# A change to a kernel

A Trainium2 kernel in raw Bass. Each change is traced through the code before it is run; then its result is given, and at the end why.

## The inputs

From the reference program:

~~~python
kernel_name = 'mk_macaron_d2_jaxref_r4_62ea2a'
~~~

The reference program's inputs, by name, type and shape:

~~~text
L0_attn_x: float32 [2, 2048, 256]
L0_attn_Wq: float32 [256, 256]
L0_attn_Wk: float32 [256, 256]
L0_attn_Wv: float32 [256, 256]
L0_attn_Wo: float32 [256, 256]
L0_ffn_gate_w: float32 [2, 256]
L0_ffn_w1: float32 [2, 256, 1024]
L0_ffn_b1: float32 [2, 1024]
L0_ffn_w2: float32 [2, 1024, 256]
L0_ffn_b2: float32 [2, 256]
L0_ffn_sw1: float32 [256, 1024]
L0_ffn_sb1: float32 [1024]
L0_ffn_sw2: float32 [1024, 256]
L0_ffn_sb2: float32 [256]
L1_attn_W_qkv: float32 [256, 256]
L1_attn_W_o: float32 [256, 256]
L1_ffn_w_gate: float32 [704, 256]
L1_ffn_w_up: float32 [704, 256]
L1_ffn_w_down: float32 [256, 704]
~~~

## The kernel

This version passes the check below. Parts that the changes do not touch are left out, as marked.

~~~python
import itertools
from contextlib import ExitStack
import concourse.bass as bass
from concourse import mybir
F32 = mybir.dt.float32
F32R = mybir.dt.float32r
BF16 = mybir.dt.bfloat16
I32 = mybir.dt.int32
U32 = mybir.dt.uint32
ALU = mybir.AluOpType
ACT = mybir.ActivationFunctionType
AX = mybir.AxisListType
P = 128
# ... lines 14 to 27 left out
        self.up = (sem, by)
# ... lines 29 to 40 left out
def build_program(nc, A):
    x_in = A["L0_attn_x"]
    nb, L, D = x_in.shape
    T = nb * L // P
    TB = L // P
    KD = D // P
# ... lines 47 to 52 left out
    NH = 16
    DH = D // NH
    GT = 4
    G = T // GT
    GW = GT * P
    HPP = P // DH
    V1 = DH + 1
    VW = 32
    assert D == KD * P and KD == 2 and DH == 16 and L % GW == 0 and NE == 3 and C0 == 8
    with ExitStack() as ctx:
# ... lines 63 to 73 left out
        psum = ctx.enter_context(nc.psum_tensor("psum", [P, 8, 512], F32))
# ... lines 75 to 88 left out
        sc = Chain(ctx.enter_context(nc.semaphore("scalar_own")))
# ... lines 90 to 97 left out
        def normalise(e, t, out):
            return e.tensor_scalar(out, x[:, t, :], mv[:, t, 0:1], rstd[:, t:t + 1], ALU.subtract, ALU.mult)
# ... lines 100 to 210 left out
        def ffn0(tag):
            with ExitStack() as scope:
# ... lines 213 to 239 left out
                XT = ring_of_pairs(scope, f"xT{tag}", [P, KD, GW], 2)
# ... lines 241 to 248 left out
                before = sb(f"before_{tag}", [P, P], BF16, scope)
# ... lines 250 to 276 left out
                xn_ok, xturn, xhi, xlo = (event(n) for n in ("xn", "f0_xturn", "xhi", "f0_xlo"))
# ... lines 278 to 334 left out
                with nc.Block() as block:
# ... lines 336 to 381 left out
                    def _(e):
                        def transposes(p, i):
# ... lines 384 to 386 left out
                            if g is not None:
                                e.wait_ge(*xn_ok(g * GT + 2 * i + 2))
# ... lines 389 to 491 left out
                    def _(e):
                        def evacuate(p, i):
# ... lines 494 to 497 left out
                            e.activation(XT[p % 2][0][:, :, 2 * i * P:2 * (i + 1) * P],
                                         psum[:, 3, :].rearrange("p (k n) -> p k n", k=KD),
                                         ACT.Copy).then_inc(*xhi.up)
# ... lines 501 to 521 left out
                        def split_high(item, dst):
                            e.wait_ge(*raw_there(item))
                            e.activation(dst, raw(item)[:], ACT.Copy).then_inc(*split_hi.up)
                        def stage(k):
                            t = SF * GT + k
                            e.wait_ge(*nmr_ok(t // GT + 1 if tag == "a" else 1))
                            if k == 0:
                                e.wait_ge(*piece_ok(0, 4))
                                e.wait_ge(*piece_ok(0, 5))
                            if k >= GT:
                                e.wait_ge(*stage_out[k % GT](k // GT))
                            e.activation(YO[1][:, k % GT, :], x[:, t, :], ACT.Identity, bias=nmr[:, t:t + 1],
                                         scale=rstd[:, t:t + 1]).then_inc(*staged.up)
                        def normal(g, i):
# ... lines 536 to 541 left out
                            for j in range(2 * i, 2 * i + 2):
                                t = g * GT + j
                                e.activation(XG[p % 2][:, j, :], x[:, t, :], ACT.Identity, bias=nmr[:, t:t + 1],
                                             scale=rstd[:, t:t + 1]).then_inc(*xn_ok.up)
                        e.wait_ge(*turned(1))
                        e.activation(b1[:].rearrange("p e c -> p (e c)"), psum[:, 0, 0:NE * C0], ACT.Copy).then_inc(
# ... lines 548 to 584 left out
                    def _(e):
# ... lines 586 to 627 left out
                        def routes():
# ... lines 629 to 633 left out
                            e.tensor_scalar(q, cut[:, 3:4], float(GW), float(-GW), ALU.mult, ALU.add).then_inc(*dv.up())
                            small(e.tensor_scalar(more, cut[:, 3:4], float(-GW), float(T * P + GW), ALU.mult, ALU.add))
                            e.tensor_scalar(mixed_i[:], row_of, q, None, ALU.add).then_inc(*dv.up())
                            small(e.tensor_scalar(back[:], pos[:], high, more, ALU.is_lt, ALU.mult))
                            small(e.tensor_tensor(back[:], back[:], second[:], ALU.mult))
                            e.tensor_tensor(back_i[:], back[:], pos[:], ALU.add).then_inc(*route_ok.up)
# ... lines 640 to 645 left out
                        def split_low(item, dst, nth):
                            hi, lo = dst
                            e.wait_ge(*split_hi(nth))
# ... lines 649 to 654 left out
                        def others():
# ... lines 656 to 658 left out
                            e.tensor_tensor(other[:, 1, :], psum[:, 3, 0:D], other[:, 1, :], ALU.add).then_inc(*other_ok.up)
                        def finish(p, chosen):
# ... lines 661 to 666 left out
                            for j in range(GT // 2):
                                ps = psum[:, 4 + p % 2 * 2 + j, :]
                                if g is None:
                                    ex = 1 if r == G else chosen[r]
                                    e.tensor_tensor(YO[r % 2][:, 2 * j:2 * j + 2, :], ps.rearrange("p (t d) -> p t d", d=D),
                                                    other[:, ex, :].unsqueeze(1).to_broadcast([P, 2, D]),
                                                    ALU.add).then_inc(*done.up)
                                else:
                                    t = g * GT + 2 * j
                                    pair = x[:, t:t + 2, :].rearrange("p t d -> p (t d)")
                                    e.scalar_tensor_tensor(out=pair, in0=ps, scalar=0.5, in1=pair, op0=ALU.mult,
                                                           op1=ALU.add).then_inc(*done.up)
# ... lines 679 to 682 left out
                        def second_bias(i):
# ... lines 684 to 688 left out
                            else:
                                e.wait_ge(*b2_ok(i))
                                e.tensor_tensor(other[:], both, other[:], ALU.add).then_inc(*b2_ok.up)
                        def add_back(k):
# ... lines 693 to 696 left out
                            e.scalar_tensor_tensor(out=x[:, t, :], in0=YO[k // GT % 2][:, k % GT, :], scalar=0.5,
                                                   in1=x[:, t, :], op0=ALU.mult, op1=ALU.add).then_inc(*added.up)
# ... lines 699 to 767 left out
                    def _(e):
# ... lines 769 to 781 left out
                        def scatter(k):
                            e.wait_ge(*pos_ok(k + 1))
                            for g in groups_of(k):
                                e.wait_ge(*xn_ok(g * GT + GT))
# ... lines 786 to 813 left out
                        e.memset(before[:], 1.0).then_inc(*pl.up())
# ... lines 815 to 860 left out
                xn_ok.close(T)
# ... lines 862 to 897 left out
        def attn0():
            with ExitStack() as scope:
# ... lines 900 to 905 left out
                XN, XT = ring(scope, "axn", [P, D], 2), ring_of_pairs(scope, "axT", [P, D], 2)
                MN, QK = sb("amn", [P, 2, 2 * D], scope=scope), ring(scope, "aqk", [P, 2 * D], 4)
                V, QT = ring(scope, "av", [P, NH * V1 + VW - V1], 4), ring(scope, "aqT", [P, 2 * KD, P], 3)
                QE, AT = ring(scope, "aqe", [P, KD, 2, P], 2), ring(scope, "aat", [P, NH, P], 2)
                ST, DN = ring(scope, "ast", [P, KD, HPP, VW], 2), ring(scope, "adn", [P, 2, NH], 2)
# ... lines 911 to 914 left out
                gu = sb("gu_raw", [P, 2, C1, D], scope=scope)
                guq = ring(scope, "gu_q", [P, D], 2)
                dn = sb("dn_raw", [P, KD, H1], scope=scope)
# ... lines 918 to 923 stand in the diff
                w_turn, w_hi, w_lo, wq_sum, wq_ok = (event(f"a0_{n}") for n in ("w_turn", "w_hi", "w_lo", "wq_sum", "wq"))
                pool_ok, ones_ok = event("a0_masks"), event("a0_ones")
                xn_ok, xhi, proj, min_ok, exp_ok = (event(n) for n in ("xn", "xhi", "a0_proj", "a0_min", "a0_exp"))
                v_ok, qk_ok, qkturn, qt_ok, qe_ok = (event(f"a0_{n}") for n in ("v", "qk", "qkturn", "qt", "qe"))
                sc_ok, st_ok, kv_ok, po_ok = (event(f"a0_{n}") for n in ("sc", "st", "kv", "po"))
                at_vec, at_act, at_pool, pmask_ok = (event(f"a0_{n}") for n in ("at_vec", "at_act", "at_pool", "pmask"))
                os_ok, oturn, ao_ok, aohi, out_ok = (event(f"a0_{n}") for n in ("os", "oturn", "ao", "aohi", "out"))
                u_ok, misc_in, misc_free = event("a0_u"), event("a0_misc_in"), event("a0_misc_free")
# ... lines 932 to 953 left out
                misc_use = {}
                for n in range(T + 8):
                    if 0 <= n - 1 < T:
                        misc_use["x", n - 1] = len(misc_use)
                    for second in (False, True):
                        if second and 0 <= n - 7 < T:
                            misc_use["o", n - 7] = len(misc_use)
                        i = weights_at(n, second)
                        if i is not None and turned_at(i):
                            misc_use["w", i] = len(misc_use)
                def four(at, q):
                    return at.rearrange("p (k r i) n -> p k r i n", k=KD, r=NH // 4)[:, :, q]
                def stage(n, lag):
                    return 0 <= n - lag < T
                with nc.Block() as block:
# ... lines 969 to 984 left out
                    def _(e):
# ... lines 986 to 991 left out
                        def spare(key):
                            if misc_use[key]:
                                e.wait_ge(*misc_free(misc_use[key]))
# ... lines 995 to 1000 left out
                        def weights(n, second):
                            i = weights_at(n, second)
                            if i is None or not turned_at(i):
                                return
                            kind, a, c = turned_at(i)
                            rows = P if c < C1 - 1 else R1
                            if kind == "plain":
                                spare(("w", i))
                                e.wait_ge(*w_in[a](3))
                                turn_raw(misc, WRAW[a]).then_inc(*misc_in.up)
                            if kind == "chunk":
                                j = a * C1 + c
                                e.wait_ge(*wq_ok(j + 1))
                                spare(("w", i))
                                for k in range(KD):
                                    m = e.transpose(misc[:, k * P:k * P + rows],
                                                    guq[j % 2][0:rows, k * P:(k + 1) * P], ident[0:rows, 0:rows])
                                m.then_inc(*misc_in.up)
                            if kind == "down":
                                e.wait_ge(*wq_ok(2 * C1 + a + 1))
                                spare(("w", i))
                                e.transpose(misc[0:rows, 0:P], dnq[:, c * P:c * P + rows],
                                            ident[:]).then_inc(*misc_in.up)
                        def divide_turn(t):
                            e.wait_ge(*os_ok(t + 1))
                            e.wait_ge(*qt_ok(min(t + 3, T)))
                            if t + 2 >= T:
                                e.wait_ge(*ao_ok(t))
                            for q in range(NH // 4):
                                m = e.transpose(pqt[:, q * P:(q + 1) * P], OS[t % 2][:, q * P:(q + 1) * P], ident[:])
                            m.then_inc(*oturn.up)
                        def x_turn(t):
                            e.wait_ge(*xn_ok(t + 1))
                            spare(("x", t))
                            for k in range(KD):
                                m = e.transpose(misc[:, k * P:(k + 1) * P], XN[t % 2][:, k * P:(k + 1) * P], ident[:])
                            m.then_inc(*misc_in.up)
                        def output(t):
                            e.wait_ge(*misc_free(misc_use["o", t] + 1))
                            e.wait_ge(*v_ok(min(t + 6, T)))
                            if t + 5 >= T:
                                e.wait_ge(*u_ok(t))
                            split_product(pv[:, 0:D], AOT[t % 2], [w[:] for w in wo0T]).then_inc(*out_ok.up)
# ... lines 1044 to 1057 stand in the diff
                                r0 = h % 4 * VW
                                m = e.matmul(po[r0:r0 + VW, h // 4 * P:(h // 4 + 1) * P], v[:, h * V1:h * V1 + VW],
                                             at[:, h, :], start=False, stop=(h // 4 == NH // 4 - 1),
                                             skip_group_check=True, tile_position=(0, r0))
                            m.then_inc(*po_ok.up)
                        def running_sum(t):
                            for k in range(KD):
                                m = e.matmul(kv[:, k, :], QK[t % 4][:, D + k * P:D + (k + 1) * P],
                                             V[t % 4][:, k * HPP * V1:(k + 1) * HPP * V1],
                                             start=(t % TB == 0 and k == 0), stop=(t % TB == TB - 1),
                                             skip_group_check=True)
# ... lines 1069 to 1102 stand in the diff
                            elif t:
                                e.wait_ge(*v_ok(t))
                            split_product(pv[:, 0:D], xt, [w[:, :, 2 * D:3 * D] for w in wqkv0T]).then_inc(*proj.up)
                        e.wait_ge(*ident_ok(1))
                        for i in range(4):
# ... lines 1108 to 1110 left out
                            turn_raw(pat[i % 2], WRAW[i % 2]).then_inc(*w_turn.up)
                        for n in range(T + 8):
                            if stage(n, 6):
                                divide_turn(n - 6)
                            if stage(n, 1):
# ... lines 1116 to 1121 stand in the diff
                            if stage(n, 5):
                                running_sum(n - 5)
                            if stage(n, 3):
                                qk_turn(n - 3)
                            if stage(n, 7):
                                t = n - 7
                                e.wait_ge(*ao_ok(t + 1))
                                spare(("o", t))
                                for k in range(KD):
# ... lines 1131 to 1143 stand in the diff
                            e.wait_ge(*misc_in(misc_use[key] + 1))
                        def weights(n, second):
                            i = weights_at(n, second)
                            if i is None or not turned_at(i):
                                return
                            kind, a, c = turned_at(i)
                            rows = P if c < C1 - 1 else R1
                            psk = misc.rearrange("p (k n) -> p k n", k=KD)
                            if kind == "plain":
                                turned(("w", i))
                                e.activation((wqkv1T, wo1T)[a][:], psk, ACT.Copy).then_inc(*misc_free.up)
                            if kind == "chunk":
                                turned(("w", i))
                                e.activation((wgT, wuT)[a][:, :, c * P:c * P + rows],
                                             misc[:, 0:KD * P].rearrange("p (k n) -> p k n", k=KD)[:, :, 0:rows],
                                             ACT.Copy).then_inc(*misc_free.up)
                            if kind == "down":
# ... lines 1161 to 1173 stand in the diff
                        for i in range(4):
                            out = wqkv0T[0][:, :, i * D:(i + 1) * D] if i < 3 else wo0T[0][:]
                            e.wait_ge(*w_turn(i + 1))
                            e.activation(out, pat[i % 2].rearrange("p (k n) -> p k n", k=KD),
                                         ACT.Copy).then_inc(*w_hi.up)
                        e.wait_ge(*ones_ok(1))
                        for n in range(T + 8):
                            if stage(n, 1):
                                t = n - 1
                                turned(("x", t))
# ... lines 1184 to 1189 stand in the diff
                                if t >= 2:
                                    e.wait_ge(*oturn(t - 1))
                                e.activation(OS[t % 2][:], po, ACT.Copy).then_inc(*os_ok.up)
                            weights(n, False)
                            if stage(n, 3):
# ... lines 1195 to 1198 left out
                                e.activation(QT[t % 3][:], pqt.rearrange("p (j n) -> p j n", n=P),
                                             ACT.Copy).then_inc(*qt_ok.up)
                            if stage(n, 7):
                                t = n - 7
                                turned(("o", t))
# ... lines 1204 to 1223 stand in the diff
                        def weights(n, second):
                            i = weights_at(n, second)
                            if i is None or not quantised_at(i):
                                return
                            a, c = quantised_at(i)
                            rows = P if c < C1 - 1 or a == 2 else R1
                            if a < 2:
                                e.wait_ge(*gu_in[a](2))
                                if a or c:
                                    e.wait_ge(*wq_ok(a * C1 + c))
                                q = Quantise(gu[0:rows, a, c, :], D, rows, qtmp, guq[c % 2][0:rows], wq_sum, wq_ok)
                            else:
                                e.wait_ge(*dn_in(1))
                                e.wait_ge(*wq_ok(CH + c))
                                q = Quantise(dn[:, c, :], H1, P, qtmp, dnq[:], wq_sum, wq_ok)
                            for step in range(7):
                                q.vector(e, step)
                        def divide(t):
                            pov, dnm = pqt.rearrange("p (h e) -> p h e", h=NH), DN[t % 2]
                            e.wait_ge(*oturn(t + 1))
                            e.tensor_scalar(dnm[:, 0, :], pov[:, :, DH], CLIP, None, ALU.max).then_inc(*dv.up())
                            e.wait_ge(*dv.now())
                            e.reciprocal(dnm[:, 1, :], dnm[:, 0, :]).then_inc(*dv.up())
                            e.wait_ge(*dv.now())
                            if t >= 2:
                                e.wait_ge(*misc_in(misc_use["o", t - 2] + 1))
                            e.tensor_tensor(AO[t % 2][:].rearrange("p (h e) -> p h e", h=NH), pov[:, :, 0:DH],
                                            dnm[:, 1, :].unsqueeze(2).to_broadcast([P, NH, DH]),
                                            ALU.mult).then_inc(*ao_ok.up)
                        def before(t):
                            st = ST[t % 2]
                            if t >= 2:
                                e.wait_ge(*po_ok(t - 1))
                            if t % TB == 0:
                                if t:
                                    e.wait_ge(*kv_ok(t))
                                e.memset(st[:], 0.0).then_inc(*st_ok.up)
                                return
                            e.wait_ge(*kv_ok(t))
# ... lines 1263 to 1274 stand in the diff
                            e.memset(v[:, NH * V1:], 0.0)
                            e.memset(v[:, 0:NH * V1].rearrange("p (h e) -> p h e", e=V1)[:, :, DH:V1], 1.0)
                        for st in ST:
# ... lines 1278 to 1281 left out
                        for i in range(4):
                            hi, lo = ([w[:, :, i * D:(i + 1) * D] for w in wqkv0T] if i < 3 else [w[:] for w in wo0T])
                            e.wait_ge(*w_hi(i + 1))
                            e.tensor_tensor(lo, pat[i % 2].rearrange("p (k n) -> p k n", k=KD), hi.bitcast(F32),
                                            ALU.subtract).then_inc(*w_lo.up)
                        e.wait_ge(*pool_ok(1))
                        e.tensor_reduce(pmask[:], hmask[:].rearrange("p (a i) n -> p i n a", i=2), AX.X,
                                        ALU.max).then_inc(*pmask_ok.up)
# ... lines 1290 to 1314 stand in the diff
                                e.wait_ge(*aohi(t + 1))
                                e.tensor_tensor(lo[:], misc[:, 0:D], hi[:].bitcast(F32),
# ... lines 1317 to 1340 stand in the diff
                            i = weights_at(n, second)
                            if i is None or not quantised_at(i - 1):
                                return
                            a, c = quantised_at(i - 1)
                            rows = P if c < C1 - 1 or a == 2 else R1
                            if a < 2:
                                j = a * C1 + c
                                e.wait_ge(*wq_sum(j + 1))
                                if j >= 2:
                                    e.wait_ge(*misc_in(misc_use["w", 7 + 2 * (j - 2)] + 1))
                                Quantise(gu[0:rows, a, c, :], D, rows, qtmp, guq[c % 2][0:rows], wq_sum, wq_ok).gpsimd(e)
                            else:
                                e.wait_ge(*wq_sum(CH + c + 1))
# ... lines 1354 to 1362 stand in the diff
                        e.wait_ge(*pl.now())
                        e.affine_select(out=causal[:], in_=one[:, 0:P], compare_op=ALU.is_ge, fill=0.0, base=0,
                                        pattern=[[1, P]], channel_multiplier=-1)
                        e.affine_select(out=hmask[:], in_=one[:].rearrange("p (h n) -> p h n", h=HPP),
                                        compare_op=ALU.is_ge, fill=0.0, base=0, pattern=[[-DH, HPP], [0, P]],
                                        channel_multiplier=1).then_inc(*pl.up())
                        e.wait_ge(*pl.now())
                        e.affine_select(out=hmask[:], in_=hmask[:], compare_op=ALU.is_ge, fill=0.0, base=DH - 1,
                                        pattern=[[DH, HPP], [0, P]], channel_multiplier=-1).then_inc(*pool_ok.up)
                        e.wait_ge(*pool_ok(1))
                        e.wait_ge(*pmask_ok(1))
                        for n in range(T + 8):
                            weights(n, False)
                            if stage(n, 3):
# ... lines 1377 to 1391 stand in the diff
                std_ok.close(1)
        def ffn1(tag, store):
            with ExitStack() as scope:
                W1 = C1 * P
                XN, XQ = ring(scope, f"fxn{tag}", [P, D], 2), ring(scope, f"fxq{tag}", [P, D], 4)
                XT, SG = ring_of_pairs(scope, f"fxT{tag}", [P, D], 2), ring(scope, f"fsg{tag}", [P, H1], 2)
# ... lines 1398 to 1407 left out
                pg, pu, px, ph, po = psum[:, 0:2, :], psum[:, 2:4, :], psum[:, 4, :], psum[:, 5:7, :], psum[:, 7, :]
# ... lines 1409 to 1413 left out
                xn_ok, xsum, xq_ok, xturn, xhi = (event(f"f1_{n}") for n in ("xn", "xsum", "xq", "xturn", "xhi"))
# ... lines 1415 to 1422 left out
                def quantise_x(t):
                    return QuantiseMax(XN[t % 2][:], D, P, TMX[t % 2], XQ[t % 4][:], xsum, xq_ok).events(t, xy, xabs)
# ... lines 1425 to 1430 left out
                with nc.Block() as block:
                    @block.tensor
                    def _(e):
# ... lines 1434 to 1472 left out
                        def down_high(t):
                            if t:
                                e.wait_ge(*u_ok(t))
                            for c in range(C1):
                                for i in range(2):
                                    e.matmul(po[:, 0:D], HT[t % 2][0][:, c * P:(c + 1) * P], wd[i][:, c, :],
                                             start=(c == i == 0), stop=False)
                        def down_low(t):
                            e.wait_ge(*hlo(t + 1))
                            for c in range(C1):
                                d = e.matmul(po[:, 0:D], HT[t % 2][1][:, c * P:(c + 1) * P], wd[0][:, c, :], start=False,
# ... lines 1484 to 1518 left out
                    def _(e):
                        def normal(t):
                            if t >= 2:
                                e.wait_ge(*xsum(t - 1))
                            e.activation(XN[t % 2][:], x[:, t, :], ACT.Identity, bias=offset[:, t:t + 1],
                                         scale=rstd[:, t:t + 1]).then_inc(*xn_ok.up)
                        def high_x(t):
# ... lines 1526 to 1528 left out
                            e.activation(XT[t % 2][0][:], px[:, 0:D], ACT.Copy).then_inc(*xhi.up)
                        def low_x(t):
                            e.wait_ge(*xleft(t + 1))
                            e.activation(XT[t % 2][1][:], px[:, 0:D], ACT.Copy).then_inc(*xlo.up)
                        e.wait_ge(*stats_ok(0))
                        std_of(e, 0, T).then_inc(*std_ok.up)
                        e.activation(wg[0][:], wgT[:], ACT.Copy).then_inc(*whi_ok.up)
# ... lines 1536 to 1541 left out
                        e.activation(wu[0][:], wuT[:], ACT.Copy).then_inc(*whi_ok.up)
                        normal(3)
                        quantise_x(2).scalar(e)
                        e.activation(wd[0][:], wdT[:], ACT.Copy).then_inc(*whi_ok.up)
                        high_x(0)
                        low_x(0)
                        for t in range(T + LAG):
# ... lines 1549 to 1554 left out
                            if t >= LAG:
# ... lines 1556 to 1558 left out
                                e.activation(HT[m % 2][0][:], phf[:, 0:W1], ACT.Copy).then_inc(*hhi.up)
# ... lines 1560 to 1565 left out
                            if t >= LAG:
                                e.wait_ge(*hleft(m + 1))
                                e.activation(HT[m % 2][1][:], phf[:, 0:W1], ACT.Copy).then_inc(*hlo.up)
# ... lines 1569 to 1573 left out
                    def _(e):
                        def residual(t):
                            e.wait_ge(*down_ok(t + 1))
                            e.scalar_tensor_tensor(out=x[:, t, :], in0=po[:, 0:D], scalar=0.5, in1=x[:, t, :],
                                                   op0=ALU.mult, op1=ALU.add).then_inc(*u_ok.up)
# ... lines 1579 to 1581 left out
                        def step_x(t, i):
                            if i == 0:
                                e.wait_ge(*xn_ok(t + 1))
# ... lines 1585 to 1664 left out
        def attn1():
            with ExitStack() as scope:
                NPT = 3
                KR = NPT * DH
                KM = KR + 2
                HALF = 64
# ... lines 1671 to 1685 left out
                XN, XT = ring(scope, "sxn", [P, D], 2), sb("sxT", [P, KD, GW], scope=scope)
# ... lines 1687 to 1699 left out
                po = psum[:, 7, :]
# ... lines 1701 to 1704 left out
                xn_ok, part0 = event("a1_xn"), event("a1_part0")
                mx_ok, fill_ok, ones_in = event("a1_mx"), event("a1_fill"), event("a1_ones_in", 16)
                st_ok, exp_ok, pv_ok, ot_ok = (event(f"a1_{n}") for n in ("st", "exp", "pv", "ot"))
# ... lines 1708 to 1780 left out
                with nc.Block() as block:
                    @block.sync
                    def _(e):
# ... lines 1784 to 1789 left out
                        for what in plan():
# ... lines 1791 to 1797 left out
                            if kind == "stack":
# ... lines 1799 to 1806 left out
                                for dst, which in ((KS[n % 2], KEY), (QS[n % 2], QRY)):
                                    for j, part in enumerate(which):
                                        src = parts[part, g * HG * DH:(g + 1) * HG * DH, b * L:(b + 1) * L].rearrange(
                                            "(r i f) n -> i f r n", i=2, f=DH)[:, :, :, cols]
                                        for i in range(2):
                                            row = HALF * i + j * DH
                                            e.dma_start(dst[row:row + DH, :, cols].bitcast(F32), src[i]).then_inc(*stack_in[n % 2].up)
# ... lines 1814 to 1826 left out
                    def _(e):
# ... lines 1828 to 1831 left out
                        for what in plan():
                            kind, *at = what
                            if kind == "turn":
                                b, t = at
                                n, ps = b * TB + t, bank(what)
                                e.wait_ge(*xn_ok(n + 1))
# ... lines 1838 to 1856 left out
                            if kind == "max":
# ... lines 1858 to 1860 left out
                                rows = slice(HALF * a, HALF * a + KR)
# ... lines 1862 to 1864 left out
                                e.matmul(bank(what), QS[n % 2][rows, pr, q0:q0 + P],
                                         KS[n % 2][rows, pr, jc * GW:(jc + 1) * GW], start=True, stop=True,
                                         tile_position=(HALF * a, 0)).then_inc(*pm_in.up)
# ... lines 1868 to 1872 left out
                            if kind == "score":
# ... lines 1874 to 1876 left out
                                rows = slice(HALF * a, HALF * a + KM)
# ... lines 1878 to 1881 left out
                                if s >= 3:
                                    e.wait_ge(*exp_ok(s - 2))
                                e.matmul(st[s % 3], KS[n % 2][rows, pr, jt * P:(jt + 1) * P],
                                         QS[n % 2][rows, pr, ic * GW:(ic + 1) * GW], start=True, stop=True,
                                         tile_position=(HALF * a, 0)).then_inc(*st_ok.up)
                            if kind == "pv":
                                j, half = at
# ... lines 1889 to 1895 left out
                                e.wait_ge(*exp_ok((j + 1) * HG))
                                for hq in range(HG):
                                    c0 = (g * HG + hq) * V1
                                    m = e.matmul(po[32 * hq:32 * hq + VW, cols], VB[b][:, jt, c0:c0 + VW],
                                                 PR[j % 2][:, hq, cols], start=(jt == half == 0), stop=(jt == TB - 1),
                                                 tile_position=(0, 32 * hq), skip_group_check=True)
# ... lines 1902 to 1926 left out
                    def _(e):
# ... lines 1928 to 1930 left out
                        for what in plan():
                            kind, *at = what
                            if kind == "turn":
# ... lines 1934 to 1938 left out
                                e.activation(XT[:, :, t % GT * P:(t % GT + 1) * P],
                                             bank(what)[:, 0:D].rearrange("p (k n) -> p k n", k=KD),
                                             ACT.Copy).then_inc(*pm_free[use[what] % 4].up)
                            if kind == "parts":
# ... lines 1943 to 1946 left out
                                e.activation(PART[o][:, 0, :], bank(what), ACT.Copy).then_inc(*part0.up)
                            if kind == "value":
                                b, t = at
                                e.wait_ge(*made(what))
                                e.activation(
                                    VB[b][:, t, 0:NH * V1].rearrange("p (h e) -> p h e", e=V1)[:, :, 0:DH],
                                    bank(what)[:, 0:D].rearrange("p (h e) -> p h e", h=NH),
                                    ACT.Copy).then_inc(*pm_free[use[what] % 4].up)
                            if kind == "score":
# ... lines 1956 to 1960 left out
                                e.activation(PR[j % 2][:, HEAD[i], :], st[s % 3], ACT.Exp,
                                             scale=float(DH) ** -0.5).then_inc(*exp_ok.up)
                            if kind == "end":
# ... lines 1964 to 1967 left out
                                e.activation(OT[:], po, ACT.Copy).then_inc(*ot_ok.up)
                            if kind == "ao":
# ... lines 1970 to 1975 left out
                                e.activation(AOT[t % 2][:], bank(what)[:, 0:D], ACT.Copy).then_inc(
# ... lines 1977 to 2077 left out
~~~

## The check

Each version is built for the chip and then run in the instruction-level simulator with its race detector on. The run must end, and the outputs must be finite and agree with the reference within bounds. A version can fail by a data race, a semaphore race, a deadlock, NaN or inf, wrong values, a read of memory that it has not written, or a refusal by the build. The simulator fills memory that was never written with NaN and refuses most reads of bytes that still belong to an earlier tile.

## Change 1, to the kernel above

~~~diff
--- before.py
+++ after.py
@@ -918,6 +918,7 @@
                 dnq = sb("dn_q", [P, H1], scope=scope)
                 misc, pqk, pv, pqt = (psum[:, b, :] for b in range(4))
                 pat, po = (psum[:, 4, :], psum[:, 5, :]), psum[:, 6, :]
+                quads = (pat[0], pat[1], po, pqk)
                 kv = psum[:, 7, 0:KD * HPP * V1].rearrange("p (k e) -> p k e", k=KD)
                 w_in = [event(f"a0_w_in{i}", 16) for i in range(2)]
                 gu_in, dn_in = [event(f"a0_gu_in{m}", 16) for m in range(2)], event("a0_dn_in", 16)
@@ -1044,14 +1045,12 @@
                         def heads_product(t):
                             qt, st, at, v = QT[t % 3], ST[t % 2], AT[t % 2], V[t % 4]
                             e.wait_ge(*st_ok(t + 1))
-                            if t:
-                                e.wait_ge(*os_ok(t))
+                            e.wait_ge(*at_vec(2 * t + 2))
                             for q in range(NH // 4):
                                 k, h0 = q * 4 // HPP, q * 4 % HPP
                                 e.matmul(po[:, q * P:(q + 1) * P],
                                          st[:, k, h0:h0 + 4, :].rearrange("p h e -> p (h e)"), qt[:, k, :],
                                          start=(q == 0), stop=False, skip_group_check=True)
-                            e.wait_ge(*at_vec(2 * t + 2))
                             e.wait_ge(*at_pool(2 * t + 2))
                             e.wait_ge(*v_ok(t + 1))
                             for h in range(NH):
@@ -1069,34 +1068,38 @@
                             m.then_inc(*kv_ok.up)
                         def qk_turn(t):
                             e.wait_ge(*qk_ok(t + 1))
+                            if t:
+                                e.wait_ge(*qt_ok(t))
                             if t >= 3:
                                 e.wait_ge(*ao_ok(t - 2))
                             for j in range(2 * KD):
                                 m = e.transpose(pqt[:, j * P:(j + 1) * P], QK[t % 4][:, j * P:(j + 1) * P], ident[:])
                             m.then_inc(*qkturn.up)
-                        def scores(t, half):
-                            j = 2 * t + half
+                        def scores(t):
                             e.wait_ge(*qe_ok(t + 1))
-                            if j:
-                                e.wait_ge(*at_vec(j))
-                                e.wait_ge(*at_act(j))
+                            e.wait_ge(*qk_ok(min(t + 3, T)))
+                            if t:
+                                e.wait_ge(*at_vec(2 * t))
+                                e.wait_ge(*at_act(2 * t))
+                                e.wait_ge(*os_ok(t))
                             else:
                                 e.wait_ge(*w_lo(4))
                             for k in range(KD):
-                                for i in range(2):
-                                    rows = slice(32 * (2 * half + i), 32 * (2 * half + i + 1))
-                                    m = e.matmul(pat[i][:, 2 * k * P:2 * (k + 1) * P], QT[t % 3][rows, KD + k, :],
+                                for q in range(4):
+                                    rows = slice(32 * q, 32 * (q + 1))
+                                    m = e.matmul(quads[q][:, 2 * k * P:2 * (k + 1) * P], QT[t % 3][rows, KD + k, :],
                                                  QE[t % 2][rows, k, :, :].rearrange("p i n -> p (i n)"),
                                                  start=(k == 0), stop=(k == KD - 1), skip_group_check=True,
-                                                 tile_position=(32 * (2 * half + i), 0))
-                                    if k == KD - 1:
-                                        m.then_inc(*sc_ok.up)
+                                                 tile_position=(32 * q, 0))
+                            m.then_inc(*sc_ok.up)
                         def project(t):
                             xt = XT[t % 2]
                             e.wait_ge(*misc_free(misc_use["x", t] + 1))
                             e.wait_ge(*w_lo(4))
                             if t:
                                 e.wait_ge(*qk_ok(t))
+                            if t >= 3:
+                                e.wait_ge(*at_act(2 * (t - 3) + 1))
                             split_product(pqk, xt, [w[:, :, 0:2 * D] for w in wqkv0T]).then_inc(*proj.up)
                             if t >= 6:
                                 e.wait_ge(*u_ok(t - 5))
@@ -1116,6 +1119,8 @@
                                 x_turn(n - 1)
                             if stage(n, 8):
                                 output(n - 8)
+                            if stage(n, 2):
+                                project(n - 2)
                             if stage(n, 5):
                                 heads_product(n - 5)
                             weights(n, False)
@@ -1131,13 +1136,9 @@
                                     m = e.transpose(misc[:, k * P:(k + 1) * P], AO[t % 2][:, k * P:(k + 1) * P],
                                                     ident[:])
                                 m.then_inc(*misc_in.up)
-                            if stage(n, 4):
-                                scores(n - 4, 0)
-                            if stage(n, 2):
-                                project(n - 2)
                             weights(n, True)
                             if stage(n, 4):
-                                scores(n - 4, 1)
+                                scores(n - 4)
                     @block.scalar
                     def _(e):
                         def turned(key):
@@ -1161,13 +1162,12 @@
                                 turned(("w", i))
                                 e.activation(wdT[0:rows, c, a * P:(a + 1) * P], misc[0:rows, 0:P],
                                              ACT.Copy).then_inc(*misc_free.up)
-                        def copy_scores(t, half):
-                            j = 2 * t + half
-                            e.wait_ge(*sc_ok(2 * j + 2))
+                        def copy_scores(t, q):
+                            e.wait_ge(*sc_ok(t + 1))
                             if t >= 2:
                                 e.wait_ge(*po_ok(t - 1))
-                            e.activation(four(AT[t % 2], 2 * half + 1),
-                                         pat[1].rearrange("p (k i n) -> p k i n", k=KD, i=2),
+                            e.activation(four(AT[t % 2], q),
+                                         quads[q].rearrange("p (k i n) -> p k i n", k=KD, i=2),
                                          ACT.Copy).then_inc(*at_act.up)
                         e.wait_ge(*stats_ok(0))
                         std_of(e, 0, T).then_inc(*std_ok.up)
@@ -1184,6 +1184,16 @@
                                 if t >= 2:
                                     e.wait_ge(*proj(2 * (t - 1)))
                                 e.activation(XT[t % 2][0][:], misc[:, 0:D], ACT.Copy).then_inc(*xhi.up)
+                            if stage(n, 2):
+                                t = n - 2
+                                e.wait_ge(*min_ok(t + 1))
+                                e.activation(MN[:, 1, :], MN[:, 0, :], ACT.Exp).then_inc(*exp_ok.up)
+                                e.wait_ge(*proj(2 * t + 2))
+                                if t >= 4:
+                                    e.wait_ge(*kv_ok(t - 3))
+                                e.activation(V[t % 4][:, 0:NH * V1].rearrange("p (h e) -> p h e", e=V1)[:, :, 0:DH],
+                                             pv[:, 0:D].rearrange("p (h e) -> p h e", h=NH),
+                                             ACT.Copy).then_inc(*v_ok.up)
                             if stage(n, 5):
                                 t = n - 5
                                 e.wait_ge(*po_ok(t + 1))
@@ -1204,20 +1214,9 @@
                                 if t >= 2:
                                     e.wait_ge(*out_ok(t - 1))
                                 e.activation(AOT[t % 2][0][:], misc[:, 0:D], ACT.Copy).then_inc(*aohi.up)
-                            if stage(n, 4):
-                                copy_scores(n - 4, 0)
-                            if stage(n, 2):
-                                t = n - 2
-                                e.wait_ge(*min_ok(t + 1))
-                                e.activation(MN[:, 1, :], MN[:, 0, :], ACT.Exp).then_inc(*exp_ok.up)
-                                e.wait_ge(*proj(2 * t + 2))
-                                if t >= 4:
-                                    e.wait_ge(*kv_ok(t - 3))
-                                e.activation(V[t % 4][:, 0:NH * V1].rearrange("p (h e) -> p h e", e=V1)[:, :, 0:DH],
-                                             pv[:, 0:D].rearrange("p (h e) -> p h e", h=NH),
-                                             ACT.Copy).then_inc(*v_ok.up)
                             weights(n, True)
                             if stage(n, 4):
+                                copy_scores(n - 4, 3)
                                 copy_scores(n - 4, 1)
                     @block.vector
                     def _(e):
@@ -1263,12 +1262,11 @@
                             e.tensor_tensor(st[:, :, :, 0:V1], kv.rearrange("p k (h e) -> p k h e", h=HPP),
                                             hmask[:, :, 0:V1].unsqueeze(1).to_broadcast([P, KD, HPP, V1]),
                                             ALU.mult).then_inc(*st_ok.up)
-                        def mask_scores(t, half):
-                            j = 2 * t + half
-                            e.wait_ge(*sc_ok(2 * j + 1))
+                        def mask_scores(t, q):
+                            e.wait_ge(*sc_ok(t + 1))
                             if t >= 2:
                                 e.wait_ge(*po_ok(t - 1))
-                            e.tensor_tensor(four(AT[t % 2], 2 * half), pat[0].rearrange("p (k i n) -> p k i n", k=KD, i=2),
+                            e.tensor_tensor(four(AT[t % 2], q), quads[q].rearrange("p (k i n) -> p k i n", k=KD, i=2),
                                             causal[:].unsqueeze(1).unsqueeze(1).to_broadcast([P, KD, 2, P]),
                                             ALU.mult).then_inc(*at_vec.up)
                         for v in V:
@@ -1290,25 +1288,41 @@
                         e.wait_ge(*ones_ok(1))
                         before(0)
                         for n in range(T + 8):
+                            if stage(n, 6):
+                                divide(n - 6)
                             if stage(n, 1):
                                 t = n - 1
                                 hi, lo = XT[t % 2]
                                 e.wait_ge(*xhi(t + 1))
                                 e.tensor_tensor(lo[:], misc[:, 0:D], hi[:].bitcast(F32),
                                                 ALU.subtract).then_inc(*misc_free.up)
-                            if stage(n, 6):
-                                divide(n - 6)
-                            if stage(n, 0):
-                                if n >= 2:
-                                    e.wait_ge(*misc_in(misc_use["x", n - 2] + 1))
-                                normalise(e, n, XN[n % 2][:]).then_inc(*xn_ok.up)
-                            weights(n, False)
+                            if stage(n, 2):
+                                t = n - 2
+                                e.wait_ge(*proj(2 * t + 1))
+                                if t:
+                                    e.wait_ge(*qk_ok(t))
+                                e.tensor_scalar(MN[:, 0, :], pqk, 0.0, None, ALU.min).then_inc(*min_ok.up)
                             if stage(n, 8):
                                 t = n - 8
                                 e.wait_ge(*out_ok(t + 1))
                                 e.tensor_tensor(x[:, t, :], pv[:, 0:D], x[:, t, :], ALU.add).then_inc(*u_ok.up)
                                 e.wait_ge(*u_ok(t + 1))
                                 tile_stats(e, t)
+                            if stage(n, 2):
+                                t = n - 2
+                                e.wait_ge(*exp_ok(t + 1))
+                                if t >= 4:
+                                    e.wait_ge(*kv_ok(t - 3))
+                                e.scalar_tensor_tensor(out=QK[t % 4][:], in0=pqk, scalar=0.0, in1=MN[:, 1, :],
+                                                       op0=ALU.max, op1=ALU.add).then_inc(*qk_ok.up)
+                            if stage(n, 0):
+                                if n >= 2:
+                                    e.wait_ge(*misc_in(misc_use["x", n - 2] + 1))
+                                normalise(e, n, XN[n % 2][:]).then_inc(*xn_ok.up)
+                            weights(n, False)
+                            weights(n, True)
+                            if stage(n, 4) and n > 4:
+                                before(n - 4)
                             if stage(n, 7):
                                 t = n - 7
                                 hi, lo = AOT[t % 2]
@@ -1317,24 +1331,7 @@
                                                 ALU.subtract).then_inc(*misc_free.up)
                             if stage(n, 4):
                                 mask_scores(n - 4, 0)
-                                if n > 4:
-                                    before(n - 4)
-                            if stage(n, 2):
-                                t = n - 2
-                                e.wait_ge(*proj(2 * t + 1))
-                                if t:
-                                    e.wait_ge(*qk_ok(t))
-                                e.tensor_scalar(MN[:, 0, :], pqk, 0.0, None, ALU.min).then_inc(*min_ok.up)
-                            weights(n, True)
-                            if stage(n, 4):
-                                mask_scores(n - 4, 1)
-                            if stage(n, 2):
-                                t = n - 2
-                                e.wait_ge(*exp_ok(t + 1))
-                                if t >= 4:
-                                    e.wait_ge(*kv_ok(t - 3))
-                                e.scalar_tensor_tensor(out=QK[t % 4][:], in0=pqk, scalar=0.0, in1=MN[:, 1, :],
-                                                       op0=ALU.max, op1=ALU.add).then_inc(*qk_ok.up)
+                                mask_scores(n - 4, 2)
                     @block.gpsimd
                     def _(e):
                         def weights(n, second):
@@ -1354,9 +1351,9 @@
                                 if c:
                                     e.wait_ge(*misc_in(misc_use["w", 5 + 2 * CH + C1] + 1))
                                 Quantise(dn[:, c, :], H1, P, qtmp, dnq[:], wq_sum, wq_ok).gpsimd(e)
-                        def mask_odd(t, half):
-                            part = four(AT[t % 2], 2 * half + 1)
-                            e.wait_ge(*at_act(2 * t + half + 1))
+                        def mask_odd(t, nth, q):
+                            part = four(AT[t % 2], q)
+                            e.wait_ge(*at_act(2 * t + nth + 1))
                             e.tensor_tensor(part, part, causal[:].unsqueeze(1).unsqueeze(1).to_broadcast([P, KD, 2, P]),
                                             ALU.mult).then_inc(*at_pool.up)
                         e.memset(one[:], 1.0).then_inc(*pl.up())
@@ -1377,15 +1374,14 @@
                                 t = n - 3
                                 e.wait_ge(*qt_ok(t + 1))
                                 if t >= 2:
-                                    e.wait_ge(*sc_ok(4 * (t - 1)))
+                                    e.wait_ge(*sc_ok(t - 1))
                                 e.tensor_tensor(QE[t % 2][:], QT[t % 3][:, 0:KD, :].unsqueeze(2).to_broadcast([P, KD, 2, P]),
                                                 pmask[:].unsqueeze(1).to_broadcast([P, KD, 2, P]),
                                                 ALU.mult).then_inc(*qe_ok.up)
                             if stage(n, 4):
-                                mask_odd(n - 4, 0)
+                                mask_odd(n - 4, 0, 3)
+                                mask_odd(n - 4, 1, 1)
                             weights(n, True)
-                            if stage(n, 4):
-                                mask_odd(n - 4, 1)
                 for ev in (xn_ok, xhi, min_ok, exp_ok, v_ok, qk_ok, qkturn, qt_ok, st_ok, kv_ok, po_ok, os_ok, oturn,
                            ao_ok, aohi, out_ok, u_ok, stats_ok):
                     ev.close(T)
~~~

### Trace

1. Hunks in order.
 - `quads = (pat[0], pat[1], po, pqk)`: banks 4, 5, 6, 1.
 - `heads_product`: `os_ok(t)` removed, `at_vec(2t+2)` moved ahead of the first write of bank 6.
 - `qk_turn`: adds `qt_ok(t)` (bank 3). `scores(t)`: both halves in one call, four row tiles, one `sc_ok` per tile, new waits `qk_ok(min(t+3,T))` and `os_ok(t)`. `project`: adds `at_act(2(t-3)+1)` (bank 1).
 - PE loop: `project` moves before `heads_product`; `scores` goes last.
 - Scalar: `copy_scores(t,q)` for q=3 then 1; exp and V copy move up.
 - Vector: `mask_scores(t,q)` for q=0, 2; `divide` first, min and QK earlier, both `weights` calls adjacent, `before` ahead of the masks.
 - GpSimd: `mask_odd(t,nth,q)` for 3, 1; QE waits `sc_ok(t-1)`; both masks precede `weights(n, True)`.

2. Shapes. `four` splits 16 heads as k=2, r=4, i=2, so head = 8k+2q+i. The matmul uses rows 32q to 32q+32 of `QT[...][rows, KD + k, :]` and writes columns 256k to 256k+256 of `quads[q]`. The readers view 512 columns as (k i n) = 2·2·128. Old r = 2·half+i is now q. Same mapping; GpSimd still touches only SBUF `AT`.

3. Row tiles in one bank? For k=0 they write banks 4, 5, 6, 1, and for k=1 the same again. Each bank belongs to one row tile, which meets the rule on different row tiles in the Trainium skill's page "PSUM — Partial Sum Buffer". `start=(k == 0)` clears that bank's bits, and k=1 overwrites the other 256 columns. One increment on the last matmul is enough: the page "TensorE: Matmul & The Clock Gate" states that MATMULs complete in program order and calls a single increment on the last tile sound.

4. `sc_ok` counts. Tile 0 gives 1, tile t gives t+1. Copies and masks wait `sc_ok(t+1)`. QE for t overwrites the buffer of t-2 and waits `sc_ok(t-1)`, meaning scores 0..t-2 are done. For t=2 that is 1. All printed uses were converted. `sc_ok` was not in the close list before either, and its name is private to this block.

5. Bank 1. Does `scores` overwrite projections still being read? At n=4, `project(2)` runs and then `scores(0)`, which waits `qk_ok(3)`: Vector has finished both its min and max reads of tile 2. Middle: n=9, `project(7)`, `scores(5)`, `qk_ok(8)`. In the tail the `min` holds it at T. Scalar reads `MN` for the exp, not bank 1.
 The other way, `project(3)` at n=5 follows `scores(0)` and waits `at_act(1)`. The first Scalar copy per tile is q=3, bank 1, so count 2(t-3)+1 is exactly that read. `project(7)` waits `at_act(9)`, which is tile 4, issued at n=8. Projects 0 to 2 precede any scores.

6. Bank 6. `scores(t)` writes it, Vector reads q=2 as its second mask (`at_vec` 2t+2), and `heads_product(t)` waits that count before its first matmul. The OS copy waits `po_ok(t+1)`. `scores(t+1)` then waits `os_ok(t+1)`. The removed `os_ok(t)` in `heads_product` is covered because `scores(t)`, one trip earlier on PE, waited it. For t=0 there is no earlier OS. Vector and Scalar never read the bank together.

7. Banks 4 and 5: `at_vec(2t)` and `at_act(2t)` cover both masks and both copies of t-1; t=0 keeps `w_lo(4)` for the weight turns.

8. Bank 3. `scores(t-1)`, whose `qe_ok(t)` implied tile t-1's QT copy, now follows `qk_turn(t)` in the same trip. Is the QT copy still ordered? The new `qt_ok(t)` does it. `divide_turn(t)` at n=t+6 waits `qt_ok(t+3)`, the last turned tile being t+2; `qk_turn(t)` waits `ao_ok(t-2)`, covering divide t-3 issued just before. In the tail `ao_ok(t)` takes over.

9. Bank 2. `output(t)` waits `v_ok(t+6)`, project t+5 being the last; `project(t)` waits `u_ok(t-5)`, covering output t-6 of the same trip. Those two still come in that order.

10. AT masks on GpSimd: nth=0 with q=3 waits `at_act(2t+1)`, nth=1 with q=1 waits 2t+2. These match the Scalar copy order 3, 1. Vector writes disjoint quarters. Reuse of `AT` two tiles on waits `po_ok(t-1)` on Scalar's copies and Vector's masks. The QT copy's own waits are left out; they are unchanged.

11. MN and QK. Min for t waits `qk_ok(t)`, so exp and max of t-1 are over. Max waits `exp_ok(t+1)`. V and QK reuse wait `kv_ok(t-3)`. `before(t)` reads bank 7 after `kv_ok(t)`, and `running_sum(t)` follows `heads_product(t)`, which waited `st_ok(t+1)`.

12. Deadlock, one middle trip n. PE: `divide_turn` needs Scalar's n-1 work; `x_turn`; `output(n-8)`; `project(n-2)` emits its first `proj`, then waits `u_ok`. Vector: divide, x low (after Scalar's high copy), min on that first `proj`, then the residual raising `u_ok`. Had the residual stood behind the max there would be a cycle exp→proj? Scalar's exp needs only `min_ok`, before its `proj(2t+2)` wait, so it does not arise. PE then finishes the V product, Scalar copies V, and heads, `running_sum` and `qk_turn` proceed.
 `before(n-4)` on Vector waits `kv_ok(n-4)` from `running_sum(n-5)` of this trip; PE's work ahead of it needs `misc_free` of x (Vector, already issued), Scalar's copies and a `wq_ok` from earlier slots. No cycle.
 `scores(n-4)` waits `qk_ok(n-1)`, which Vector issues mid-trip, and `os_ok(n-4)`, from Scalar's trip n-1.

13. Adjacent Vector `weights` calls. Could `weights(n, True)` wait on GpSimd work now behind both odd masks? Those masks need PE scores, behind an output turn whose low part Vector does later. That would be a cycle if quantise slots were consecutive. The printed index `7 + 2 * (j - 2)` puts chunk turns two slots apart, and `5 + 2 * CH + C1` puts a block of C1 turns between the two down parts. `quantised_at` and `weights_at` are left out, but with this spacing Vector waits for a GpSimd item of an earlier slot: (n, False), ahead of the masks, or (n-1, True), which depends on nothing in Vector's trip n. Not a cycle on the printed evidence.

14. `misc` order: x, w False, o, w True on PE, matching `misc_use`; Scalar keeps x, w, o, w. Vector's x low and o low keep their relative order.

15. Last trips. For n ≥ T+4 there are no scores; `heads_product(T-1)` at n=T+4 finds `at_vec(2T)` and `at_pool(2T)`. Outputs T-5.. use `u_ok(t)`. Counts for closed events stay T.

16. Weighing: no fault was found. The riskiest new access is the scores quarter in `pqk`, closed by `e.wait_ge(*qk_ok(min(t + 3, T)))` one way and `e.wait_ge(*at_act(2 * (t - 3) + 1))` the other. The remaining doubt is the unseen slot functions in step 13. The forecast is a pass.

Verdict before the run: it passes the check (chance of passing: 88 in 100).

### Result

The version passed the check. It also gave the right result on a Trainium2 chip.

## Why change 1 passed

A near version failed with a data race:

~~~text
PsumBankConflict: PSUM bank conflict (core 0): PE WRITE(psum) and the earlier Activation READ(psum) both use PSUM bank 3, partitions 0-31, and nothing orders them: the earlier instruction is Activation instruction #394 and engine PE is only synchronized with Activation instructions through #393.
Prior Instruction I-9824 : ACT Activation wait:S[a0_qkturn]>=1 out=[dt.float32@aqT0_set:[[512, 128], [1, 512]]] in=[dt.float32@psum_set+1536:[[4096, 128], [1, 512]], 0, 1, 0] func=ActivationFunctionType.Copy  update:S[a0_qt]++1
[cut]
~~~

From that version to this one:

~~~diff
--- before.py
+++ after.py
@@ -1069,4 +1069,6 @@
                         def qk_turn(t):
                             e.wait_ge(*qk_ok(t + 1))
+                            if t:
+                                e.wait_ge(*qt_ok(t))
                             if t >= 3:
                                 e.wait_ge(*ao_ok(t - 2))
~~~

The place that the near version breaks is bank 3, `pqt`. In `qk_turn(t)` PE overwrites it, while Scalar copies tile t-1 out of it into `QT` and raises `qt_ok`.

Before the change that copy was ordered indirectly. `qk_turn(t)` waits `qk_ok(t + 1)`, Vector's max for that tile waits `exp_ok(t + 1)`, and Scalar issued that exp in trip t+2 behind the `QT` copy of tile t-1. The change moves the exp ahead of the copy in the same trip, so `qk_ok(t + 1)` no longer implies the copy. The added `e.wait_ge(*qt_ok(t))` orders it directly.

The near version lacks only that wait. Its message names a PE write to bank 3 against the Activation read that waits `S[a0_qkturn]>=1` and raises `a0_qt`, which is tile 0's copy. PE is synchronised only through #393, one instruction short of #394. The PE instruction is not printed; it is likely `qk_turn(1)`, whose wait is now `qt_ok(1)`.

The message gives the rule that two engines' accesses to one bank and quadrant need an order. The Trainium skill's page "PSUM — Partial Sum Buffer" says the same for the chip, where such an overlap raises an error.

The trace in hindsight. The forecast was right. Step 8 decided the bank 3 case with the right line, `qt_ok(t)`, but explained the need for it wrongly. It says `scores(t-1)` "now follows `qk_turn(t)` in the same trip". The old loop also ran `qk_turn(n - 3)` before `scores(n - 4, 0)`. What was lost is the exp's place behind the `QT` copy on Scalar.

Step 12 is false in "`os_ok(n-4)`, from Scalar's trip n-1". That count is the OS copy of tile n-5, made under `stage(n, 5)` in trip n. No cycle follows, since PE issues `heads_product(n - 5)` earlier in that trip.

Step 13 rested on the unprinted `weights_at` and `quantised_at`; the run settles that no deadlock arises there. Step 10 left the `QT` copy's own waits open, and the check found no race there.

To carry over. When an instruction that raises a semaphore moves ahead of another on its queue, list the accesses that waiters on that semaphore had ordered through the old position, and check that each is still ordered, for instance by its own wait, PSUM bank reuse included.
